# A change to a kernel

A Trainium2 kernel in raw Bass for eight cores. Each change is traced through the code before it is run; then its result is given, and at the end why.

## The inputs

From the reference program:

~~~python
kernel_name = 'mk_lm_tower_d1_tok_ids2048_r4_8c0732'
~~~

The reference program's inputs, by name, type and shape, before any split over the cores:

~~~text
x: int32 [8, 256]
L0_tok_emb: float32 [12500, 75]
L0_tok_W: float32 [75, 512]
L0_tok_b: float32 [512]
L0_attn_Wq: float32 [512, 512]
L0_attn_Wk: float32 [512, 512]
L0_attn_Wv: float32 [512, 512]
L0_attn_Wo: float32 [512, 512]
L0_attn_lambda_q1: float32 [16]
L0_attn_lambda_k1: float32 [16]
L0_attn_lambda_q2: float32 [16]
L0_attn_lambda_k2: float32 [16]
L0_attn_subln_weight: float32 [32]
L0_ffn_w13: float32 [2816, 512]
L0_ffn_w2: float32 [512, 1408]
L0_ffn_norm_w: float32 [1408]
~~~

## The kernel

This version passes the check below. Parts that the changes do not touch are left out, as marked.

~~~python
import numpy as np
import concourse.bass as bass
from concourse import mybir
from concourse.alu_op_type import AluOpType as ALU
from contextlib import ExitStack
F32 = mybir.dt.float32
F32R = mybir.dt.float32r
BF16 = mybir.dt.bfloat16
I32 = mybir.dt.int32
ACT = mybir.ActivationFunctionType
AX = mybir.AxisListType
CORES = 8
T, D, E = 256, 512, 75
H, HD = 16, 16
VD = 2 * HD
F = 1408
P = 128
KD = D // P
KF = F // P
TT = T // P
HC = P // VD
NCH = H // HC
SR = 3 * VD
UNITS = TT * H
PAIRS = UNITS // 2
HH = H // 2
NORM_W = HH * VD
LAMBDA_INIT = 0.8 - 0.6 * float(np.exp(-0.3 * 12))
EPS = 1e-5
ROUND = 1.5 * 2.0 ** 23
CHUNKS = [(0, 512), (512, 512), (1024, 384)]
NC = len(CHUNKS)
HALF_BLOCKS = [range(KD // 2), range(KD // 2, KD)]
WARM_UPS = [9, 10, 3]
KEEP_UPS = 4
BUSY_PAIRS = (0, 7, 8, 10, 13, 14, 15)
SLOTS = 6
IQ_HALVES = [(0, 6), (6, KF)]
W2_PIECES = [(0, 3), (3, 6), (6, 9), (9, KF)]
VAR, RSTD, AMAX, SCALE, INV, MS, RMS, AMAX2, SCALE2, INV2 = range(10)
def schedule():
    jobs = [("WU", 0), ("VT", 0), ("EM", 0), ("EM", 1), ("WU", 1), ("LN", 0), ("LN", 1), ("XT", 0), ("XT", 1)]
    jobs += [("QK", 0), ("LM", 0), ("QK", 1), ("FS", 0), ("FS", 1), ("QK", 2), ("FS", 2), ("FS", 3), ("QK", 3), ("LM", 1)]
    jobs += [("FL", n) for n in range(4)]
    middle = {
        7: [("N1", (0, 0))], 8: [("N2", (0, 0))], 9: [("N3", (0, 0))], 10: [("AC", (0, 0))],
        11: [("NS", (0, 1)), ("N2", (0, 1))], 12: [("N3", (0, 1))], 13: [("AC", (0, 1))],
    }
    end = {
        0: [("V", (0, 0))], 1: [("V", (0, 1)), ("V", (1, 0))], 2: [("V", (1, 1))], 6: [("FS", 4), ("FS", 5), ("FL", 4)],
        7: [("NS", (0, 0))], 8: [("FL", 5), ("FS", 6), ("FS", 7), ("FL", 6), ("FL", 7)], 9: [("AT", (0, 0))],
        10: [("WO", (0, 0)), ("N1", (0, 1)), ("FS", 8), ("FS", 9), ("FL", 8)], 11: [("WO", (0, 1)), ("FL", 9)],
        12: [("AT", (0, 1)), ("FS", 10), ("FS", 11), ("FL", 10), ("FL", 11)], 13: [("WO", (0, 2)), ("WO", (0, 3))],
        15: [("N1", (1, 0)), ("L1", 0)], 16: [("NS", (1, 0)), ("N2", (1, 0)), ("F2", 0), ("L2", 0), ("F3", 0)], 17: [("N3", (1, 0)), ("L3", 0), ("AT", (1, 0))],
    }
    jobs += [("S", 0)]
    for t in range(PAIRS + 3):
        units = [u for u in (2 * t, 2 * t + 1) if u < UNITS]
        mixed = 1 <= t <= PAIRS
        jobs += [("S", u + 1) for u in units if u + 1 < UNITS]
        if units:
            jobs += [("MAX", units[0])]
        if mixed:
            jobs += [("RS", t - 1)]
        if units:
            jobs += [("MAX", units[1])]
        jobs += middle.get(t, [])
        if mixed:
            jobs += [("RT", t - 1), ("MIX", t - 1)]
        jobs += [("EXP", u) for u in units]
        if 2 <= t < PAIRS + 2:
            jobs += [("DT", t - 2)]
        if 3 <= t:
            jobs += [("AV", t - 3)]
        jobs += end.get(t, [])
    jobs += [("AC", (1, 0)), ("N1", (1, 1)), ("NS", (1, 1)), ("QT", 0), ("WO", (1, 0)), ("WO", (1, 1)), ("U1", (0, 0)), ("N2", (1, 1)), ("F2", 1),
             ("N3", (1, 1)), ("AT", (1, 1)), ("AC", (1, 1)), ("F3", 1), ("G1", (0, 0)), ("WO", (1, 2)), ("WO", (1, 3)), ("F2", 2),
             ("U3", (0, 0)), ("U1", (0, 1)), ("L1", 1), ("F3", 2), ("G1", (0, 1)), ("U3", (0, 1)), ("L2", 1), ("G2", (0, 0)), ("G3", (0, 0)), ("U1", (0, 2)), ("L3", 1), ("F2", 3), ("F3", 3),
             ("QT", 1), ("U3", (0, 2)), ("G1", (0, 2)), ("U1", (1, 0)), ("U3", (1, 0)), ("G2", (0, 1)), ("G2", (0, 2)), ("G3", (0, 1)), ("G3", (0, 2)),
             ("GA", (0, 0)), ("GA", (0, 1)), ("G1", (1, 0)), ("U1", (1, 1)), ("U3", (1, 1)), ("GA", (0, 2)), ("I1", 0), ("G1", (1, 1)),
             ("G2", (1, 0)), ("G3", (1, 0)), ("I2", (0, 0)), ("U1", (1, 2)), ("U3", (1, 2)), ("G1", (1, 2)),
             ("G2", (1, 1)), ("G3", (1, 1)), ("GA", (1, 0)), ("I2", (0, 1)), ("IT", (0, 0)), ("G2", (1, 2)), ("G3", (1, 2)), ("GA", (1, 1)),
             ("IT", (0, 1)), ("WU", 2), ("DN", (0, 0)), ("DN", (0, 1)), ("I1", 1),
             ("I2", (1, 0)), ("I2", (1, 1)), ("IT", (1, 0)), ("IT", (1, 1)), ("DN", (1, 0)), ("DN", (1, 1)), ("Y", 0), ("Y", 1)]
    return jobs
SCHEDULE = schedule()
PE_KINDS = ("VT", "EM", "XT", "QK", "V", "S", "DT", "AV", "AT", "WO", "QT", "U1", "U3", "IT", "DN")
FIXED_BANKS = {
    ("VT", 0): 6, ("EM", 0): 7, ("EM", 1): 6, ("XT", 0): 7, ("XT", 1): 6,
    ("V", 0): 6, ("V", 1): 7,
    ("AT", (0, 0)): 6, ("AT", (0, 1)): 6, ("WO", 0): 7, ("QT", 0): 6,
    ("AT", (1, 0)): 6, ("AT", (1, 1)): 3, ("WO", 1): 7, ("QT", 1): 3,
    ("U1", (0, 0)): 0, ("U3", (0, 0)): 1, ("U1", (0, 1)): 2, ("U3", (0, 1)): 6, ("U1", (0, 2)): 0, ("U3", (0, 2)): 1,
# ... lines 94 to 96 left out
BANK_OF_STAGE = {"AC": "AT", "G1": "U1", "G2": "U3", "L1": "WO", "Y": "DN"}
def banks_of(kind, n):
    if kind in BANK_OF_STAGE:
        return [FIXED_BANKS[BANK_OF_STAGE[kind], n]]
    if kind in ("S", "MAX", "EXP"):
        return [n % 3]
    if kind == "QK":
        return [(0, 4), (1, 5), (2, 3), (4, 5)][n]
    if kind == "DT":
        return [3]
    if kind == "AV":
        return [4 + (n // (HH // 2)) % 2]
    if kind in ("V", "WO", "DN"):
        return [FIXED_BANKS[kind, n[0]]]
    return [FIXED_BANKS[kind, n]] if (kind, n) in FIXED_BANKS else []
def half_of_pair(p):
    return divmod(p // (HH // 2), 2)
def need(eng, sem, value):
    if value > 0:
        eng.wait_ge(sem, value)
class Steps:
    def __init__(self, eng, sem):
        self.eng, self.sem, self.done = eng, sem, 0
    def __call__(self, ins):
        self.done += 1
        ins.then_inc(self.sem, 1)
        self.eng.wait_ge(self.sem, self.done)
def overlay(nc, first, then):
    def size(tensors):
        return sum(int(np.prod(shape[1:])) * mybir.dt.size(dt) for _, shape, dt in tensors)
    with ExitStack() as held:
        early = [held.enter_context(nc.sbuf_tensor(*x)) for x in first]
    rest = size(first) - size(then)
    if rest > 0:
        then = then + [(f"after_{then[-1][0]}", [P, rest // mybir.dt.size(F32)], F32)]
    return early, [nc.sbuf_tensor(*x) for x in then]
def build(nc, ids, emb, tok_w, tok_b, wq_t, wk_t, wv_t, wo_t, lams, subln, w13_t, w2_t, norm_w, out):
    scratch = nc.dram_tensor("qk_parts", (NCH, P, 4, T), F32, kind="Internal").ap()
    with ExitStack() as ctx:
        def sb(name, shape, dt=F32):
            return ctx.enter_context(nc.sbuf_tensor(name, shape, dt))
        def laid(first, then):
            early, late = overlay(nc, first, then)
            return early, [ctx.enter_context(x) for x in late]
        def sem(name):
            return ctx.enter_context(nc.semaphore(name))
        (w13_raw,), (w13_lo,) = laid([("w13_raw", [P, KD, 2 * F], F32)], [("w13_lo", [P, KD, 2 * F], F32R)])
        w13_hi = sb("w13_hi", [P, KD, 2 * F], F32R)
        (k_stack, q_stack), (w2_hi, iq, iq_t, inner_1, q_t_1, _) = laid(
            [("k_stack", [P, H, 2 * T], F32R), ("q_stack", [P, H, P], F32R)],
            [("w2_hi", [P, KF, D], F32R), ("iq", [P, F], BF16), ("iq_t", [P, KF, P], F32R), ("inner_1", [P, F], F32), ("q_t_1", [P, KD, P], F32R)])
        with ExitStack() as held:
            wqkv = held.enter_context(nc.sbuf_tensor("wqkv", [P, 3, KD, D], F32))
        with ExitStack() as held:
            w2_raw = held.enter_context(nc.sbuf_tensor("w2_raw", [P, KF, D], F32))
        w2_lo = sb("w2_lo", [P, KF, D], F32R)
        a_t = sb("a_t", [P, KD, P])
        (emb_w, x, vecs, vec_t), (probs, d_t, attn) = laid(
            [("emb_w", [E + 1, D], F32), ("x", [P, TT, D], F32), ("vecs", [P, TT, E], F32), ("vec_t", [E + 1, TT, P], F32)],
            [("probs", [P, SLOTS, 2, T], F32), ("d_t", [P, 2, 2, TT, P], F32), ("attn", [P, H, VD], F32)])
        (x_t, qk_parts), (inv_sum, ssq, rms, col, sum_sq, amax_3, q, relu, gated_0, q_t, _) = laid(
            [("x_t", [P, KD, T], F32), ("qk_parts_sb", [P, 2, 4, T], F32R)],
            [("inv_sum", [P, TT, H], F32), ("ssq", [P, TT, H], F32), ("rms", [P, TT, H], F32), ("ffn_col", [P, TT, 10], F32),
             ("sum_sq", [P, TT, NC], F32), ("amax_3", [P, TT, NC], F32), ("q", [P, D], BF16), ("relu", [P, 512], F32),
             ("gated", [P, F], F32), ("q_t", [P, KD, P], F32R)])
# ... lines 162 to 166 left out
        wo = sb("wo", [P, KD, D])
# ... lines 168 to 170 left out
        ident, ident_b = sb("ident", [P, P]), sb("ident_b", [P, P], BF16)
# ... lines 172 to 177 left out
        lam_in, lam_p = sb("lam_in", [P, 4, HD]), sb("lam_p", [P, 2, HD])
        lam_s, lam_e, neg_lam = sb("lam_s", [P, 2]), sb("lam_e", [P, 2]), sb("neg_lam", [P, 1])
        subln_col = sb("subln_col", [P, 1])
        bank = [ctx.enter_context(nc.psum_tensor(f"bank{n}", [P, 512], F32)) for n in range(8)]
        inner_of = [gated_0[:, :], inner_1[:, :]]
        squares = [bank[4 + half][:, NORM_W:2 * NORM_W].rearrange("p (h e) -> p h e", h=HH) for half in range(2)]
        idx_in, gathered, emb_w_in = sem("idx_in"), [sem("gathered0"), sem("gathered1")], sem("emb_w_in")
        w_in = [sem(f"w_in{n}") for n in range(4)]
        lam_in_ok, norm_in = sem("lam_in_ok"), sem("norm_in")
        w13_in, w2_in = [sem(f"w13_in{n}") for n in range(2 * NC)], [sem(f"w2_in{n}") for n in range(len(W2_PIECES))]
        ident_zero, ident_ok, ident_b_ok, memsets = sem("ident_zero"), sem("ident_ok"), sem("ident_b_ok"), sem("memsets")
        stack_zero = sem("stack_zero")
        lam_sums, lam_exp, lam_ok = sem("lam_sums"), sem("lam_exp"), sem("lam_ok")
        vec_turned, vec_t_ok, emb_done, h_ok = sem("vec_turned"), sem("vec_t_ok"), sem("emb_done"), sem("h_ok")
        var_ok, rstd_ok, x_ok, x_turned, x_t_ok = sem("var_ok"), sem("rstd_ok"), sem("x_ok"), sem("x_turned"), sem("x_t_ok")
        qk_done, qk_hi_ok, qk_lo_ok = sem("qk_done"), sem("qk_hi_ok"), sem("qk_lo_ok")
        qk_stored, stacked = [sem(f"qk_stored{c}") for c in range(NCH)], [[sem(f"stacked{i}{c}") for c in range(NCH)] for i in range(TT)]
        first_q_stacked = sem("first_q_stacked")
        v_done, v_ok = sem("v_done"), sem("v_ok")
        scored, max_ok, exp_ok, mixed_ok = sem("scored"), sem("max_ok"), sem("exp_ok"), sem("mixed_ok")
        rs_ok, rt_ok = sem("rs_ok"), sem("rt_ok")
# ... lines 199 to 209 left out
        def w13_piece(w, n):
            c0, w_ = CHUNKS[n // 2]
            return w[:, :, (n % 2) * F + c0:(n % 2) * F + c0 + w_]
        def w13_part(w, n):
            return w13_piece(w, n // 2)[:, (n % 2) * (KD // 2):(n % 2 + 1) * (KD // 2), :]
        def parts_of(c):
            return scratch[c].rearrange("(h s) x t -> x s h t", h=HC)
        def q_rows(r, c):
            return q_stack[r * VD:(r + 1) * VD, c * HC:(c + 1) * HC, :].bitcast(F32)
        block = ctx.enter_context(nc.Block())
        @block.sync
        def _(sp):
            sp.dma_start(idx[:, :], ids).then_inc(idx_in, 16)
            sp.dma_start(emb_w[0:E, :], tok_w).then_inc(emb_w_in, 16)
            sp.dma_start(emb_w[E:E + 1, :], tok_b).then_inc(emb_w_in, 16)
            for i in range(TT):
                sp.wait_ge(gathered[i], 16)
            for n, src in enumerate((wq_t, wk_t, wv_t)):
                sp.dma_start(wqkv[:, n, :, :], src.rearrange("(k p) e -> p k e", p=P)).then_inc(w_in[n], 16)
            for r in range(P // VD):
                sp.dma_start(subln_col[r * VD:(r + 1) * VD, :], subln).then_inc(lam_in_ok, 16)
            for n, lv in enumerate(lams):
                sp.dma_start(lam_in[:, n, :], lv.partition_broadcast(P)).then_inc(lam_in_ok, 16)
            def load_w13(n):
                sp.dma_start(w13_piece(w13_raw, n), w13_piece(w13_t.rearrange("(k p) f -> p k f", p=P), n)).then_inc(w13_in[n], 16)
            def load_q(i, c):
                for r, part in enumerate((0, 0, 2)):
                    sp.dma_start(q_rows(r, c), parts_of(c)[part][:, :, i * P:(i + 1) * P]).then_inc(stacked[i][c], 16)
            def load_k(c):
                for r, part in enumerate((1, 3, 1)):
                    for a in range(2):
                        rows = slice(r * VD + a * HD, r * VD + (a + 1) * HD)
                        sp.dma_start(k_stack[rows, c * HC:(c + 1) * HC, a * T:(a + 1) * T].bitcast(F32),
                                     parts_of(c)[part, a * HD:(a + 1) * HD]).then_inc(stacked[0][c], 16)
            def load_w2(n):
                k0, k1 = W2_PIECES[n]
                sp.dma_start(w2_raw[:, k0:k1, :], w2_t.rearrange("(k p) d -> p k d", p=P)[:, k0:k1, :]).then_inc(w2_in[n], 16)
            for n in range(2):
                load_w13(n)
            def store_parts(c):
                sp.wait_ge(qk_lo_ok, 2 * (c + 1))
                sp.dma_start(scratch[c], qk_parts[:, c % 2, :, :].bitcast(F32)).then_inc(qk_stored[c], 16)
            store_parts(0)
            sp.wait_ge(stack_zero, 1)
            for c in range(NCH):
                if c + 1 < NCH:
                    store_parts(c + 1)
                sp.wait_ge(qk_stored[c], 16)
                if c > 0:
                    load_q(0, c)
                load_k(c)
            for c in range(NCH):
                sp.wait_ge(scored, (c + 1) * HC)
                load_q(1, c)
                load_w13(2 + c)
                if c == 0:
                    sp.dma_start(wo[:, :, :], wo_t.rearrange("(k p) e -> p k e", p=P)).then_inc(w_in[3], 16)
            sp.dma_start(norm_b[:, :], norm_w.partition_broadcast(P)).then_inc(norm_in, 16)
            sp.wait_ge(qk_done, 2 * NCH)
            sp.wait_ge(v_done, TT)
            for n in range(len(W2_PIECES)):
                load_w2(n)
            for i in range(TT):
                sp.wait_ge(y_ok, i + 1)
                sp.dma_start(out[i * P:(i + 1) * P, :], h[:, i, :]).then_inc(y_stored[i], 16)
            for i in range(TT):
                sp.wait_ge(y_stored[i], 16)
        @block.gpsimd
        def _(pool):
            pool.memset(ident[:, :], 0.0).then_inc(ident_zero, 1)
            pool.wait_ge(ident_zero, 1)
            pool.affine_select(out=ident[:, :], in_=ident[:, :], compare_op=ALU.not_equal, fill=1.0,
                               base=0, pattern=[[-1, P]], channel_multiplier=1).then_inc(ident_ok, 1)
            pool.wait_ge(idx_in, 16)
            for i in range(TT):
                pool.indirect_dma_start(out=vecs[:, i, :], out_offset=None, in_=emb,
                                        in_offset=bass.IndirectOffsetOnAxis(ap=idx[:, i:i + 1], axis=0)).then_inc(gathered[i], 16)
            pool.wait_ge(ident_ok, 1)
            pool.tensor_copy(ident_b[:, :], ident[:, :]).then_inc(ident_b_ok, 1)
            pool.wait_ge(memsets, 1)
            def rsqrt(dst, src, n, ready, level, done):
                pool.wait_ge(ready, level)
                pool.tensor_tensor(dst, src, minus_half[:, 0:n], ALU.pow).then_inc(done, 1)
            for kind, n in SCHEDULE:
                if kind == "LN":
                    rsqrt(rstd[:, n:n + 1], var_eps[:, n:n + 1], 1, var_ok, n + 1, rstd_ok)
                elif kind == "N2":
                    i, half = n
                    heads = slice(half * HH, (half + 1) * HH)
                    rsqrt(rms[:, i, heads], ssq[:, i, heads], HH, ssq_ok, 2 * i + half + 1, rms_ok)
                elif kind == "L1":
                    rsqrt(col[:, n, RSTD:RSTD + 1], col[:, n, VAR:VAR + 1], 1, var2_ok, n + 1, rstd2_ok)
                elif kind == "I1":
                    rsqrt(col[:, n, RMS:RMS + 1], col[:, n, MS:MS + 1], 1, ms_ok, n + 1, rms2_ok)
                elif kind == "QK" and n == 0:
                    pool.wait_ge(qk_stored[0], 16)
                    for r, part in enumerate((0, 0, 2)):
                        pool.dma_start(q_rows(r, 0), parts_of(0)[part][:, :, 0:P]).then_inc(first_q_stacked, 16)
                elif kind == "FL":
                    pool.wait_ge(w13_hi_ok[n % 2], n // 2 + 1)
                    pool.tensor_tensor(w13_part(w13_lo, n), w13_part(w13_raw, n), w13_part(w13_hi, n).bitcast(F32),
                                       ALU.subtract).then_inc(w13_lo_ok, 1)
                elif kind == "F3":
                    k0, k1 = W2_PIECES[n]
                    pool.wait_ge(w2_hi_ok[n % 2], n // 2 + 1)
                    pool.tensor_tensor(w2_lo[:, k0:k1, :], w2_raw[:, k0:k1, :], w2_hi[:, k0:k1, :].bitcast(F32),
                                       ALU.subtract).then_inc(w2_lo_ok, 1)
                elif kind == "G3" and n[0] == 0:
                    c0, w = CHUNKS[n[1]]
                    if n[1] == 0:
                        pool.wait_ge(norm_in, 16)
                    pool.wait_ge(sums_ok, n[1] + 1)
                    pool.tensor_tensor(gated_0[:, c0:c0 + w], gated_0[:, c0:c0 + w], norm_b[:, c0:c0 + w], ALU.mult).then_inc(inner_ok, 1)
                elif kind == "G3" and n[1] < NC - 1:
                    c0, w = CHUNKS[n[1]]
                    pool.wait_ge(gated_ok, NC + n[1] + 1)
                    pool.tensor_tensor(inner_1[:, c0:c0 + w], gated_of[1][:, c0:c0 + w], norm_b[:, c0:c0 + w], ALU.mult).then_inc(inner_ok, 1)
        @block.scalar
        def _(act):
            activation = nc.scalar.activation
            for kind, n in SCHEDULE:
                b = [bank[k] for k in banks_of(kind, n)]
                if kind == "VT":
                    act.wait_ge(vec_turned, 1)
                    act.wait_ge(memsets, 2)
                    activation(vec_t[0:E, :, :], b[0][0:E, 0:T].rearrange("p (i t) -> p i t", i=TT), ACT.Copy).then_inc(vec_t_ok, 1)
                elif kind == "EM":
                    act.wait_ge(emb_done, n + 1)
                    activation(h[:, n, :], b[0][:, :], ACT.Copy, scale=float(np.sqrt(np.float32(D)))).then_inc(h_ok, 1)
                elif kind == "XT":
                    act.wait_ge(x_turned, n + 1)
                    activation(x_t[:, :, n * P:(n + 1) * P], b[0][:, :].rearrange("p (k t) -> p k t", k=KD), ACT.Copy).then_inc(x_t_ok, 1)
                elif kind == "QK":
                    act.wait_ge(qk_done, 2 * n + 1)
                    if n >= 2:
                        act.wait_ge(qk_stored[n - 2], 16)
                    activation(qk_parts[:, n % 2, 0, :], b[0][:, 0:T], ACT.Copy, scale=HD ** -0.5).then_inc(qk_hi_ok, 1)
                    act.wait_ge(qk_done, 2 * n + 2)
                    activation(qk_parts[:, n % 2, 1, :], b[1][:, 0:T], ACT.Copy).then_inc(qk_hi_ok, 1)
                elif kind == "V" and n[1] == 1:
                    act.wait_ge(v_done, n[0] + 1)
                    activation(v[:, n[0], :], b[0][:, :], ACT.Copy).then_inc(v_ok, 1)
                elif kind == "LM" and n == 1:
                    act.wait_ge(lam_sums, 1)
                    activation(lam_e[:, :], lam_s[:, :], ACT.Exp).then_inc(lam_exp, 1)
                elif kind == "EXP":
                    act.wait_ge(max_ok, n + 1)
                    if n == 0:
                        act.wait_ge(x_turned, TT)
                    need(act, d_turned, (n - SLOTS) // 2 + 1)
                    for a in range(2):
                        activation(probs[:, n % SLOTS, a, :], b[0][:, a * T:(a + 1) * T], ACT.Exp, bias=neg_max[:, n, a:a + 1],
                                   accum_out=sums[:, n, a:a + 1]).then_inc(exp_ok, 1)
                elif kind == "DT":
                    act.wait_ge(d_turned, n + 1)
                    need(act, av_done, n - 1)
                    activation(d_t[:, n % 2, :, :, :], b[0][:, :].rearrange("p (u j t) -> p u j t", u=2, j=TT), ACT.Copy).then_inc(d_t_ok, 1)
                elif kind == "NS":
                    i, half = n
# ... lines 369 to 395 left out
                elif kind == "G3":
                    i, c = n
                    c0, w = CHUNKS[c]
                    act.wait_ge(gated_ok, NC * i + c + 1)
                    activation(relu_of[(NC * i + c) % 2][:, 0:w], gated_of[i][:, c0:c0 + w], ACT.Square,
                               accum_out=sum_sq[:, i, c:c + 1]).then_inc(sums_ok, 1)
                elif kind == "I2":
                    i, half = n
# ... lines 404 to 406 left out
                    if n == (0, 0):
                        act.wait_ge(scored, UNITS)
                    activation(iq[:, k0 * P:k1 * P], inner_of[i][:, k0 * P:k1 * P], ACT.Copy, bias=-ROUND).then_inc(iq_ok, 1)
                elif kind == "IT":
                    i, half = n
# ... lines 412 to 414 left out
                    activation(iq_t[:, k0:k1, :], b[0][:, :].bitcast(BF16)[:, 0:(k1 - k0) * P].rearrange("p (k t) -> p k t", t=P),
                               ACT.Copy).then_inc(iq_t_ok, 1)
                elif kind == "FS" and n % 2 == 0:
                    act.wait_ge(w13_in[n // 2], 16)
                    activation(w13_part(w13_hi, n), w13_part(w13_raw, n), ACT.Copy).then_inc(w13_hi_ok[0], 1)
                elif kind == "F2" and n % 2 == 0:
                    k0, k1 = W2_PIECES[n]
                    act.wait_ge(w2_in[n], 16)
                    act.wait_ge(scored, H + k1)
                    activation(w2_hi[:, k0:k1, :], w2_raw[:, k0:k1, :], ACT.Copy).then_inc(w2_hi_ok[0], 1)
        @block.vector
        def _(dve):
            vec = nc.vector
            step = Steps(dve, dve_step)
            vec.memset(minus_half[:, :], -0.5).then_inc(memsets, 1)
            vec.memset(vec_t[:, :, :], 1.0).then_inc(memsets, 1)
            vec.memset(k_stack[:, :, :].bitcast(F32), 0.0).then_inc(stack_zero, 1)
            def c_(i, k):
                return col[:, i, k:k + 1]
            def mean_variance(i):
                step(vec.bn_stats(stats[:, i, :], h[:, i, :]))
                step(vec.bn_aggr(mv[:, i, :], stats[:, i, :]))
            for kind, n in SCHEDULE:
                b = [bank[k] for k in banks_of(kind, n)]
                if kind == "LN":
                    dve.wait_ge(h_ok, n + 1)
                    mean_variance(n)
                    vec.tensor_scalar(var_eps[:, n:n + 1], mv[:, n, 1:2], EPS, None, ALU.add).then_inc(var_ok, 1)
                    dve.wait_ge(rstd_ok, n + 1)
                    vec.tensor_scalar(x[:, n, :], h[:, n, :], mv[:, n, 0:1], rstd[:, n:n + 1], ALU.subtract, ALU.mult).then_inc(x_ok, 1)
                elif kind == "QK":
                    dve.wait_ge(qk_hi_ok, 2 * n + 1)
                    vec.scalar_tensor_tensor(out=qk_parts[:, n % 2, 2, :], in0=b[0][:, 0:T], scalar=HD ** -0.5,
                                             in1=qk_parts[:, n % 2, 0, :].bitcast(F32), op0=ALU.mult, op1=ALU.subtract).then_inc(qk_lo_ok, 1)
                    dve.wait_ge(qk_hi_ok, 2 * n + 2)
                    vec.tensor_tensor(qk_parts[:, n % 2, 3, :], b[1][:, 0:T], qk_parts[:, n % 2, 1, :].bitcast(F32),
                                      ALU.subtract).then_inc(qk_lo_ok, 1)
                elif kind == "LM" and n == 0:
                    dve.wait_ge(lam_in_ok, 16 * (len(lams) + P // VD))
                    step(vec.tensor_tensor(lam_p[:, :, :], lam_in[:, 0:4:2, :], lam_in[:, 1:4:2, :], ALU.mult))
                    vec.tensor_reduce(lam_s[:, :], lam_p[:, :, :], AX.X, ALU.add).then_inc(lam_sums, 1)
                    vec.tensor_scalar(subln_col[:, :], subln_col[:, :], 1.0 - LAMBDA_INIT, None, ALU.mult).then_inc(lam_ok, 1)
                elif kind == "LM":
                    dve.wait_ge(lam_exp, 1)
                    step(vec.tensor_tensor(neg_lam[:, :], lam_e[:, 1:2], lam_e[:, 0:1], ALU.subtract))
                    step(vec.tensor_scalar(neg_lam[:, :], neg_lam[:, :], -LAMBDA_INIT, None, ALU.add))
                elif kind == "MAX":
                    dve.wait_ge(scored, n + 1)
                    vec.tensor_reduce(neg_max[:, n, :], b[0][:, :].rearrange("p (a t) -> p a t", a=2), AX.X, ALU.max,
                                      negate=True).then_inc(max_ok, 1)
                elif kind == "RS":
                    dve.wait_ge(exp_ok, 4 * (n + 1))
                    us = slice(2 * n, 2 * n + 2)
                    vec.reciprocal(ratio[:, us], sums[:, us, 1]).then_inc(rs_ok, 1)
                elif kind == "RT":
                    dve.wait_ge(rs_ok, n + 1)
                    us = slice(2 * n, 2 * n + 2)
                    vec.scalar_tensor_tensor(out=ratio[:, us], in0=sums[:, us, 0], scalar=neg_lam[:, 0:1], in1=ratio[:, us],
                                             op0=ALU.mult, op1=ALU.mult).then_inc(rt_ok, 1)
                elif kind == "MIX":
                    dve.wait_ge(rt_ok, n + 1)
# ... lines 476 to 535 left out
                elif kind == "I1":
                    dve.wait_ge(sums_ok, NC * (n + 1))
                    step(vec.tensor_reduce(c_(n, MS), sum_sq[:, n, :], AX.X, ALU.add))
                    vec.tensor_scalar(c_(n, MS), c_(n, MS), 1.0 / F, EPS, ALU.mult, ALU.add).then_inc(ms_ok, 1)
                    step(vec.tensor_reduce(c_(n, AMAX2), amax_3[:, n, :], AX.X, ALU.max))
                    dve.wait_ge(rms2_ok, n + 1)
                    step(vec.tensor_scalar(c_(n, AMAX2), c_(n, AMAX2), c_(n, RMS), 1e-5, ALU.mult, ALU.max))
                    step(vec.reciprocal(c_(n, SCALE2), c_(n, AMAX2)))
                    vec.tensor_scalar(c_(n, INV2), c_(n, AMAX2), 1.0 / 127.0, None, ALU.mult)
                    step(vec.tensor_scalar(c_(n, SCALE2), c_(n, SCALE2), 127.0, c_(n, RMS), ALU.mult, ALU.mult))
                elif kind == "I2":
# ... lines 547 to 549 left out
                    step(vec.tensor_scalar(part, part, c_(i, SCALE2), 127.0, ALU.mult, ALU.min))
                    vec.tensor_scalar(part, part, -128.0, ROUND, ALU.max, ALU.add).then_inc(biased2_ok, 1)
                elif kind == "FS" and n % 2 == 1:
                    dve.wait_ge(w13_in[n // 2], 16)
                    vec.tensor_copy(w13_part(w13_hi, n), w13_part(w13_raw, n)).then_inc(w13_hi_ok[1], 1)
                elif kind == "F2" and n % 2 == 1:
                    k0, k1 = W2_PIECES[n]
                    dve.wait_ge(w2_in[n], 16)
                    dve.wait_ge(scored, H + k1)
                    vec.tensor_copy(w2_hi[:, k0:k1, :], w2_raw[:, k0:k1, :]).then_inc(w2_hi_ok[1], 1)
                elif kind == "Y":
                    dve.wait_ge(down_done, n + 1)
                    vec.scalar_tensor_tensor(out=h[:, n, :], in0=b[0][:, :], scalar=c_(n, INV2), in1=h[:, n, :],
                                             op0=ALU.mult, op1=ALU.add).then_inc(y_ok, 1)
        @block.tensor
        def _(pe):
            matmul, transpose = nc.tensor.matmul, nc.tensor.transpose
            def freed(kind, n):
                return {"VT": lambda: (vec_t_ok, 1), "EM": lambda: (h_ok, n + 1), "XT": lambda: (x_t_ok, n + 1),
                        "QK": lambda: (qk_lo_ok, 2 * (n + 1)), "V": lambda: (v_ok, n[0] + 1), "S": lambda: (exp_ok, 2 * (n + 1)),
                        "DT": lambda: (d_t_ok, n + 1), "AV": lambda: (ssq_ok, n // (HH // 2) + 1),
                        "AT": lambda: (a_t_ok, 2 * n[0] + n[1] + 1), "WO": lambda: (var2_ok, n[0] + 1), "QT": lambda: (q_t_ok, n + 1),
                        "U1": lambda: (relu_ok, NC * n[0] + n[1] + 1),
                        "U3": lambda: (gated_ok, NC * n[0] + n[1] + 1), "IT": lambda: (iq_t_ok, 2 * n[0] + n[1] + 1),
                        "DN": lambda: (y_ok, n[0] + 1)}[kind]()
            holder = {}
            for kind, n in SCHEDULE:
# ... lines 577 to 579 left out
                for k in banks_of(kind, n):
                    held = holder.get(k)
                    same_sum = held and kind == held[0] and (kind == "AV" and half_of_pair(n) == half_of_pair(held[1])
                                                             or kind in ("V", "WO", "DN") and n[0] == held[1][0])
                    if held and not same_sum:
                        pe.wait_ge(*freed(*held))
                    holder[k] = (kind, n)
                if kind == "WU":
                    if 0 in holder:
                        pe.wait_ge(*freed(*holder[0]))
                    pe.wait_ge(ident_ok, 1)
                    for _ in range(WARM_UPS[n]):
                        matmul(bank[0][:, 0:P], ident[:, :], ident[:, :], start=True, stop=True)
                elif kind == "VT":
                    pe.wait_ge(ident_ok, 1)
                    for i in range(TT):
                        pe.wait_ge(gathered[i], 16)
                        last = transpose(b[0][0:E, i * P:(i + 1) * P], vecs[:, i, :], ident[:, :])
                    last.then_inc(vec_turned, 1)
                elif kind == "EM":
                    pe.wait_ge(vec_t_ok, 1)
                    pe.wait_ge(emb_w_in, 32)
                    matmul(b[0][:, :], vec_t[:, n, :], emb_w[:, :], start=True, stop=True).then_inc(emb_done, 1)
                elif kind == "XT":
                    pe.wait_ge(x_ok, n + 1)
                    for k in range(KD):
                        last = transpose(b[0][:, k * P:(k + 1) * P], x[:, n, k * P:(k + 1) * P], ident[:, :])
                    last.then_inc(x_turned, 1)
                elif kind == "QK":
                    pe.wait_ge(x_t_ok, TT)
                    for a in range(2):
                        pe.wait_ge(w_in[a], 16)
                        for k in range(KD):
                            last = matmul(b[a][:, 0:T], wqkv[:, a, k, n * P:(n + 1) * P], x_t[:, k, :],
                                          start=(k == 0), stop=(k == KD - 1))
                        last.then_inc(qk_done, 1)
                elif kind == "V":
                    pe.wait_ge(w_in[2], 16)
                    i, half = n
                    for k in HALF_BLOCKS[half]:
                        last = matmul(b[0][:, :], x_t[:, k, i * P:(i + 1) * P], wqkv[:, 2, k, :], start=(k == 0), stop=(k == KD - 1))
                    if half == 1:
                        last.then_inc(v_done, 1)
                elif kind == "S":
                    i, hd = divmod(n, H)
                    if hd % HC == 0:
                        pe.wait_ge(stacked[i][hd // HC], 16 * (6 if n == 0 else 9 if i == 0 else 3))
                        if n == 0:
                            pe.wait_ge(first_q_stacked, 16 * 3)
                    matmul(b[0][:, :], q_stack[0:SR, hd, :], k_stack[0:SR, hd, :], start=True, stop=True).then_inc(scored, 1)
                elif kind == "DT":
                    for s in range(2):
                        u = 2 * n + s
                        pe.wait_ge(mixed_ok, u + 1)
                        for j in range(TT):
                            last = transpose(b[0][:, (s * TT + j) * P:(s * TT + j + 1) * P], probs[:, u % SLOTS, 0, j * P:(j + 1) * P], ident[:, :])
                    last.then_inc(d_turned, 1)
                elif kind == "AV":
                    pe.wait_ge(d_t_ok, n + 1)
                    pe.wait_ge(v_ok, TT)
                    pe.wait_ge(w13_hi_ok[0], 1)
                    for _ in range(KEEP_UPS if n not in BUSY_PAIRS else 0):
                        matmul(b[0][:, NORM_W:2 * NORM_W], w13_hi[:, 0, 0:P], w13_hi[:, 0, 0:NORM_W], start=True, stop=True)
# ... lines 643 to 649 left out
                elif kind == "AT":
                    i, half = n
                    pe.wait_ge(attn_ok, 2 * i + half + 1)
                    flat = attn[:, :, :].rearrange("p h e -> p (h e)")
                    for k in range(2):
# ... lines 655 to 699 left out
def kernel(**inputs):
# ... lines 701 to 715 left out
    d = {k: nc.dram_tensor(k, v.shape, mybir.dt.from_np(v.dtype), kind="ExternalInput").ap() for k, v in of_core[0].items()}
    out = nc.dram_tensor("h_out", (T, D), F32, kind="ExternalOutput").ap()
# ... lines 718 to 722 left out
~~~

## The check

Each version is built for the chip and then run in the instruction-level simulator with its race detector on. The run must end, and the outputs must be finite and agree with the reference within bounds. A version can fail by a data race, a semaphore race, a deadlock, NaN or inf, wrong values, a read of memory that it has not written, or a refusal by the build. The simulator fills memory that was never written with NaN and refuses most reads of bytes that still belong to an earlier tile. The race detector takes semaphore waits and drains, with what follows from them, as order. Queue order serves between TensorE's matmuls and transposes, except in the row-tile case below; on another engine it does not order a compute instruction's write after an earlier compute instruction's read, whatever the distance. It also counts as data races, when nothing orders them, two engines on one PSUM bank and 32-partition quadrant, reads included; two matmuls from different row tiles of one tiling mode into one bank and quadrant; and two Pool instructions in which different Q7 cores both read or both write the same 16 partitions, the cores being counted from each operand's start partition. A wait on an engine's compute instruction covers its earlier compute instructions. Most reads of SBUF or PSUM bytes last written under another tensor's name are refused, padding included.

## Change 1, to the kernel above

~~~diff
--- before.py
+++ after.py
@@ -40,14 +40,13 @@
 VAR, RSTD, AMAX, SCALE, INV, MS, RMS, AMAX2, SCALE2, INV2 = range(10)
 def schedule():
     jobs = [("WU", 0), ("VT", 0), ("EM", 0), ("EM", 1), ("WU", 1), ("LN", 0), ("LN", 1), ("XT", 0), ("XT", 1)]
-    jobs += [("QK", 0), ("LM", 0), ("QK", 1), ("FS", 0), ("FS", 1), ("QK", 2), ("FS", 2), ("FS", 3), ("QK", 3), ("LM", 1)]
-    jobs += [("FL", n) for n in range(4)]
+    jobs += [("QK", 0), ("LM", 0), ("QK", 1), ("LM", 1)]
     middle = {
         7: [("N1", (0, 0))], 8: [("N2", (0, 0))], 9: [("N3", (0, 0))], 10: [("AC", (0, 0))],
         11: [("NS", (0, 1)), ("N2", (0, 1))], 12: [("N3", (0, 1))], 13: [("AC", (0, 1))],
     }
     end = {
-        0: [("V", (0, 0))], 1: [("V", (0, 1)), ("V", (1, 0))], 2: [("V", (1, 1))], 6: [("FS", 4), ("FS", 5), ("FL", 4)],
+        0: [("V", (0, 0)), ("V", (0, 1))], 1: [("QK", 2), ("V", (1, 0))], 2: [("V", (1, 1))], 3: [("QK", 3), ("FS", 0), ("FS", 1)], 4: [("FS", 2), ("FS", 3), ("FL", 0), ("FL", 1)], 5: [("FL", 2), ("FL", 3)], 6: [("FS", 4), ("FS", 5), ("FL", 4)],
         7: [("NS", (0, 0))], 8: [("FL", 5), ("FS", 6), ("FS", 7), ("FL", 6), ("FL", 7)], 9: [("AT", (0, 0))],
         10: [("WO", (0, 0)), ("N1", (0, 1)), ("FS", 8), ("FS", 9), ("FL", 8)], 11: [("WO", (0, 1)), ("FL", 9)],
         12: [("AT", (0, 1)), ("FS", 10), ("FS", 11), ("FL", 10), ("FL", 11)], 13: [("WO", (0, 2)), ("WO", (0, 3))],
@@ -87,7 +86,7 @@
 PE_KINDS = ("VT", "EM", "XT", "QK", "V", "S", "DT", "AV", "AT", "WO", "QT", "U1", "U3", "IT", "DN")
 FIXED_BANKS = {
     ("VT", 0): 6, ("EM", 0): 7, ("EM", 1): 6, ("XT", 0): 7, ("XT", 1): 6,
-    ("V", 0): 6, ("V", 1): 7,
+    ("V", 0): 3, ("V", 1): 6,
     ("AT", (0, 0)): 6, ("AT", (0, 1)): 6, ("WO", 0): 7, ("QT", 0): 6,
     ("AT", (1, 0)): 6, ("AT", (1, 1)): 3, ("WO", 1): 7, ("QT", 1): 3,
     ("U1", (0, 0)): 0, ("U3", (0, 0)): 1, ("U1", (0, 1)): 2, ("U3", (0, 1)): 6, ("U1", (0, 2)): 0, ("U3", (0, 2)): 1,
@@ -101,7 +100,7 @@
     if kind in ("S", "MAX", "EXP"):
         return [n % 3]
     if kind == "QK":
-        return [(0, 4), (1, 5), (2, 3), (4, 5)][n]
+        return [(4, 5), (6, 7), (4, 5), (7, 5)][n]
     if kind == "DT":
         return [3]
     if kind == "AV":
@@ -131,7 +130,6 @@
         then = then + [(f"after_{then[-1][0]}", [P, rest // mybir.dt.size(F32)], F32)]
     return early, [nc.sbuf_tensor(*x) for x in then]
 def build(nc, ids, emb, tok_w, tok_b, wq_t, wk_t, wv_t, wo_t, lams, subln, w13_t, w2_t, norm_w, out):
-    scratch = nc.dram_tensor("qk_parts", (NCH, P, 4, T), F32, kind="Internal").ap()
     with ExitStack() as ctx:
         def sb(name, shape, dt=F32):
             return ctx.enter_context(nc.sbuf_tensor(name, shape, dt))
@@ -142,8 +140,8 @@
             return ctx.enter_context(nc.semaphore(name))
         (w13_raw,), (w13_lo,) = laid([("w13_raw", [P, KD, 2 * F], F32)], [("w13_lo", [P, KD, 2 * F], F32R)])
         w13_hi = sb("w13_hi", [P, KD, 2 * F], F32R)
-        (k_stack, q_stack), (w2_hi, iq, iq_t, inner_1, q_t_1, _) = laid(
-            [("k_stack", [P, H, 2 * T], F32R), ("q_stack", [P, H, P], F32R)],
+        (k_split, q_all), (w2_hi, iq, iq_t, inner_1, q_t_1) = laid(
+            [("k_split", [P, NCH, 2, T], F32), ("q_all", [P, NCH, T], F32)],
             [("w2_hi", [P, KF, D], F32R), ("iq", [P, F], BF16), ("iq_t", [P, KF, P], F32R), ("inner_1", [P, F], F32), ("q_t_1", [P, KD, P], F32R)])
         with ExitStack() as held:
             wqkv = held.enter_context(nc.sbuf_tensor("wqkv", [P, 3, KD, D], F32))
@@ -154,8 +152,8 @@
         (emb_w, x, vecs, vec_t), (probs, d_t, attn) = laid(
             [("emb_w", [E + 1, D], F32), ("x", [P, TT, D], F32), ("vecs", [P, TT, E], F32), ("vec_t", [E + 1, TT, P], F32)],
             [("probs", [P, SLOTS, 2, T], F32), ("d_t", [P, 2, 2, TT, P], F32), ("attn", [P, H, VD], F32)])
-        (x_t, qk_parts), (inv_sum, ssq, rms, col, sum_sq, amax_3, q, relu, gated_0, q_t, _) = laid(
-            [("x_t", [P, KD, T], F32), ("qk_parts_sb", [P, 2, 4, T], F32R)],
+        (x_t,), (inv_sum, ssq, rms, col, sum_sq, amax_3, q, relu, gated_0, q_t) = laid(
+            [("x_t", [P, KD, T], F32)],
             [("inv_sum", [P, TT, H], F32), ("ssq", [P, TT, H], F32), ("rms", [P, TT, H], F32), ("ffn_col", [P, TT, 10], F32),
              ("sum_sq", [P, TT, NC], F32), ("amax_3", [P, TT, NC], F32), ("q", [P, D], BF16), ("relu", [P, 512], F32),
              ("gated", [P, F], F32), ("q_t", [P, KD, P], F32R)])
@@ -178,6 +176,7 @@
         lam_in, lam_p = sb("lam_in", [P, 4, HD]), sb("lam_p", [P, 2, HD])
         lam_s, lam_e, neg_lam = sb("lam_s", [P, 2]), sb("lam_e", [P, 2]), sb("neg_lam", [P, 1])
         subln_col = sb("subln_col", [P, 1])
+        half_mask = sb("half_mask", [P, 2])
         bank = [ctx.enter_context(nc.psum_tensor(f"bank{n}", [P, 512], F32)) for n in range(8)]
         inner_of = [gated_0[:, :], inner_1[:, :]]
         squares = [bank[4 + half][:, NORM_W:2 * NORM_W].rearrange("p (h e) -> p h e", h=HH) for half in range(2)]
@@ -186,13 +185,11 @@
         lam_in_ok, norm_in = sem("lam_in_ok"), sem("norm_in")
         w13_in, w2_in = [sem(f"w13_in{n}") for n in range(2 * NC)], [sem(f"w2_in{n}") for n in range(len(W2_PIECES))]
         ident_zero, ident_ok, ident_b_ok, memsets = sem("ident_zero"), sem("ident_ok"), sem("ident_b_ok"), sem("memsets")
-        stack_zero = sem("stack_zero")
+        masked = sem("masked")
         lam_sums, lam_exp, lam_ok = sem("lam_sums"), sem("lam_exp"), sem("lam_ok")
         vec_turned, vec_t_ok, emb_done, h_ok = sem("vec_turned"), sem("vec_t_ok"), sem("emb_done"), sem("h_ok")
         var_ok, rstd_ok, x_ok, x_turned, x_t_ok = sem("var_ok"), sem("rstd_ok"), sem("x_ok"), sem("x_turned"), sem("x_t_ok")
-        qk_done, qk_hi_ok, qk_lo_ok = sem("qk_done"), sem("qk_hi_ok"), sem("qk_lo_ok")
-        qk_stored, stacked = [sem(f"qk_stored{c}") for c in range(NCH)], [[sem(f"stacked{i}{c}") for c in range(NCH)] for i in range(TT)]
-        first_q_stacked = sem("first_q_stacked")
+        qk_done, q_all_ok, k_split_ok = sem("qk_done"), sem("q_all_ok"), sem("k_split_ok")
         v_done, v_ok = sem("v_done"), sem("v_ok")
         scored, max_ok, exp_ok, mixed_ok = sem("scored"), sem("max_ok"), sem("exp_ok"), sem("mixed_ok")
         rs_ok, rt_ok = sem("rs_ok"), sem("rt_ok")
@@ -212,10 +209,6 @@
             return w[:, :, (n % 2) * F + c0:(n % 2) * F + c0 + w_]
         def w13_part(w, n):
             return w13_piece(w, n // 2)[:, (n % 2) * (KD // 2):(n % 2 + 1) * (KD // 2), :]
-        def parts_of(c):
-            return scratch[c].rearrange("(h s) x t -> x s h t", h=HC)
-        def q_rows(r, c):
-            return q_stack[r * VD:(r + 1) * VD, c * HC:(c + 1) * HC, :].bitcast(F32)
         block = ctx.enter_context(nc.Block())
         @block.sync
         def _(sp):
@@ -232,38 +225,14 @@
                 sp.dma_start(lam_in[:, n, :], lv.partition_broadcast(P)).then_inc(lam_in_ok, 16)
             def load_w13(n):
                 sp.dma_start(w13_piece(w13_raw, n), w13_piece(w13_t.rearrange("(k p) f -> p k f", p=P), n)).then_inc(w13_in[n], 16)
-            def load_q(i, c):
-                for r, part in enumerate((0, 0, 2)):
-                    sp.dma_start(q_rows(r, c), parts_of(c)[part][:, :, i * P:(i + 1) * P]).then_inc(stacked[i][c], 16)
-            def load_k(c):
-                for r, part in enumerate((1, 3, 1)):
-                    for a in range(2):
-                        rows = slice(r * VD + a * HD, r * VD + (a + 1) * HD)
-                        sp.dma_start(k_stack[rows, c * HC:(c + 1) * HC, a * T:(a + 1) * T].bitcast(F32),
-                                     parts_of(c)[part, a * HD:(a + 1) * HD]).then_inc(stacked[0][c], 16)
             def load_w2(n):
                 k0, k1 = W2_PIECES[n]
                 sp.dma_start(w2_raw[:, k0:k1, :], w2_t.rearrange("(k p) d -> p k d", p=P)[:, k0:k1, :]).then_inc(w2_in[n], 16)
             for n in range(2):
                 load_w13(n)
-            def store_parts(c):
-                sp.wait_ge(qk_lo_ok, 2 * (c + 1))
-                sp.dma_start(scratch[c], qk_parts[:, c % 2, :, :].bitcast(F32)).then_inc(qk_stored[c], 16)
-            store_parts(0)
-            sp.wait_ge(stack_zero, 1)
-            for c in range(NCH):
-                if c + 1 < NCH:
-                    store_parts(c + 1)
-                sp.wait_ge(qk_stored[c], 16)
-                if c > 0:
-                    load_q(0, c)
-                load_k(c)
-            for c in range(NCH):
-                sp.wait_ge(scored, (c + 1) * HC)
-                load_q(1, c)
-                load_w13(2 + c)
-                if c == 0:
-                    sp.dma_start(wo[:, :, :], wo_t.rearrange("(k p) e -> p k e", p=P)).then_inc(w_in[3], 16)
+            sp.dma_start(wo[:, :, :], wo_t.rearrange("(k p) e -> p k e", p=P)).then_inc(w_in[3], 16)
+            for n in range(2, 2 * NC):
+                load_w13(n)
             sp.dma_start(norm_b[:, :], norm_w.partition_broadcast(P)).then_inc(norm_in, 16)
             sp.wait_ge(qk_done, 2 * NCH)
             sp.wait_ge(v_done, TT)
@@ -301,10 +270,6 @@
                     rsqrt(col[:, n, RSTD:RSTD + 1], col[:, n, VAR:VAR + 1], 1, var2_ok, n + 1, rstd2_ok)
                 elif kind == "I1":
                     rsqrt(col[:, n, RMS:RMS + 1], col[:, n, MS:MS + 1], 1, ms_ok, n + 1, rms2_ok)
-                elif kind == "QK" and n == 0:
-                    pool.wait_ge(qk_stored[0], 16)
-                    for r, part in enumerate((0, 0, 2)):
-                        pool.dma_start(q_rows(r, 0), parts_of(0)[part][:, :, 0:P]).then_inc(first_q_stacked, 16)
                 elif kind == "FL":
                     pool.wait_ge(w13_hi_ok[n % 2], n // 2 + 1)
                     pool.tensor_tensor(w13_part(w13_lo, n), w13_part(w13_raw, n), w13_part(w13_hi, n).bitcast(F32),
@@ -341,11 +306,7 @@
                     activation(x_t[:, :, n * P:(n + 1) * P], b[0][:, :].rearrange("p (k t) -> p k t", k=KD), ACT.Copy).then_inc(x_t_ok, 1)
                 elif kind == "QK":
                     act.wait_ge(qk_done, 2 * n + 1)
-                    if n >= 2:
-                        act.wait_ge(qk_stored[n - 2], 16)
-                    activation(qk_parts[:, n % 2, 0, :], b[0][:, 0:T], ACT.Copy, scale=HD ** -0.5).then_inc(qk_hi_ok, 1)
-                    act.wait_ge(qk_done, 2 * n + 2)
-                    activation(qk_parts[:, n % 2, 1, :], b[1][:, 0:T], ACT.Copy).then_inc(qk_hi_ok, 1)
+                    activation(q_all[:, n, :], b[0][:, 0:T], ACT.Copy, scale=HD ** -0.5).then_inc(q_all_ok, 1)
                 elif kind == "V" and n[1] == 1:
                     act.wait_ge(v_done, n[0] + 1)
                     activation(v[:, n[0], :], b[0][:, :], ACT.Copy).then_inc(v_ok, 1)
@@ -420,7 +381,7 @@
                 elif kind == "F2" and n % 2 == 0:
                     k0, k1 = W2_PIECES[n]
                     act.wait_ge(w2_in[n], 16)
-                    act.wait_ge(scored, H + k1)
+                    act.wait_ge(scored, UNITS)
                     activation(w2_hi[:, k0:k1, :], w2_raw[:, k0:k1, :], ACT.Copy).then_inc(w2_hi_ok[0], 1)
         @block.vector
         def _(dve):
@@ -428,7 +389,8 @@
             step = Steps(dve, dve_step)
             vec.memset(minus_half[:, :], -0.5).then_inc(memsets, 1)
             vec.memset(vec_t[:, :, :], 1.0).then_inc(memsets, 1)
-            vec.memset(k_stack[:, :, :].bitcast(F32), 0.0).then_inc(stack_zero, 1)
+            dve.wait_ge(ident_ok, 1)
+            vec.tensor_reduce(half_mask[:, :], ident[:, :].rearrange("p (b a s) -> p a b s", b=P // VD, a=2), AX.XY, ALU.add).then_inc(masked, 1)
             def c_(i, k):
                 return col[:, i, k:k + 1]
             def mean_variance(i):
@@ -443,12 +405,10 @@
                     dve.wait_ge(rstd_ok, n + 1)
                     vec.tensor_scalar(x[:, n, :], h[:, n, :], mv[:, n, 0:1], rstd[:, n:n + 1], ALU.subtract, ALU.mult).then_inc(x_ok, 1)
                 elif kind == "QK":
-                    dve.wait_ge(qk_hi_ok, 2 * n + 1)
-                    vec.scalar_tensor_tensor(out=qk_parts[:, n % 2, 2, :], in0=b[0][:, 0:T], scalar=HD ** -0.5,
-                                             in1=qk_parts[:, n % 2, 0, :].bitcast(F32), op0=ALU.mult, op1=ALU.subtract).then_inc(qk_lo_ok, 1)
-                    dve.wait_ge(qk_hi_ok, 2 * n + 2)
-                    vec.tensor_tensor(qk_parts[:, n % 2, 3, :], b[1][:, 0:T], qk_parts[:, n % 2, 1, :].bitcast(F32),
-                                      ALU.subtract).then_inc(qk_lo_ok, 1)
+                    dve.wait_ge(masked, 1)
+                    dve.wait_ge(qk_done, 2 * n + 2)
+                    for a in range(2):
+                        vec.tensor_scalar(k_split[:, n, a, :], b[1][:, 0:T], half_mask[:, a:a + 1], None, ALU.mult).then_inc(k_split_ok, 1)
                 elif kind == "LM" and n == 0:
                     dve.wait_ge(lam_in_ok, 16 * (len(lams) + P // VD))
                     step(vec.tensor_tensor(lam_p[:, :, :], lam_in[:, 0:4:2, :], lam_in[:, 1:4:2, :], ALU.mult))
@@ -555,7 +515,7 @@
                 elif kind == "F2" and n % 2 == 1:
                     k0, k1 = W2_PIECES[n]
                     dve.wait_ge(w2_in[n], 16)
-                    dve.wait_ge(scored, H + k1)
+                    dve.wait_ge(scored, UNITS)
                     vec.tensor_copy(w2_hi[:, k0:k1, :], w2_raw[:, k0:k1, :]).then_inc(w2_hi_ok[1], 1)
                 elif kind == "Y":
                     dve.wait_ge(down_done, n + 1)
@@ -566,7 +526,7 @@
             matmul, transpose = nc.tensor.matmul, nc.tensor.transpose
             def freed(kind, n):
                 return {"VT": lambda: (vec_t_ok, 1), "EM": lambda: (h_ok, n + 1), "XT": lambda: (x_t_ok, n + 1),
-                        "QK": lambda: (qk_lo_ok, 2 * (n + 1)), "V": lambda: (v_ok, n[0] + 1), "S": lambda: (exp_ok, 2 * (n + 1)),
+                        "QK": lambda: (k_split_ok, 2 * (n + 1)), "V": lambda: (v_ok, n[0] + 1), "S": lambda: (exp_ok, 2 * (n + 1)),
                         "DT": lambda: (d_t_ok, n + 1), "AV": lambda: (ssq_ok, n // (HH // 2) + 1),
                         "AT": lambda: (a_t_ok, 2 * n[0] + n[1] + 1), "WO": lambda: (var2_ok, n[0] + 1), "QT": lambda: (q_t_ok, n + 1),
                         "U1": lambda: (relu_ok, NC * n[0] + n[1] + 1),
@@ -583,6 +543,8 @@
                                                              or kind in ("V", "WO", "DN") and n[0] == held[1][0])
                     if held and not same_sum:
                         pe.wait_ge(*freed(*held))
+                        if held[0] == "QK":
+                            pe.wait_ge(q_all_ok, held[1] + 1)
                     holder[k] = (kind, n)
                 if kind == "WU":
                     if 0 in holder:
@@ -622,11 +584,11 @@
                         last.then_inc(v_done, 1)
                 elif kind == "S":
                     i, hd = divmod(n, H)
-                    if hd % HC == 0:
-                        pe.wait_ge(stacked[i][hd // HC], 16 * (6 if n == 0 else 9 if i == 0 else 3))
-                        if n == 0:
-                            pe.wait_ge(first_q_stacked, 16 * 3)
-                    matmul(b[0][:, :], q_stack[0:SR, hd, :], k_stack[0:SR, hd, :], start=True, stop=True).then_inc(scored, 1)
+                    c, rows = hd // HC, slice(hd % HC * VD, (hd % HC + 1) * VD)
+                    pe.wait_ge(q_all_ok, c + 1)
+                    pe.wait_ge(k_split_ok, 2 * (c + 1))
+                    matmul(b[0][:, :], q_all[rows, c, i * P:(i + 1) * P], k_split[rows, c, :, :].rearrange("p a t -> p (a t)"),
+                           start=True, stop=True).then_inc(scored, 1)
                 elif kind == "DT":
                     for s in range(2):
                         u = 2 * n + s
~~~

### Trace

1. Hunks in order.
- `schedule()`: FS 0-3 and FL 0-3 leave the preamble. QK 2 goes to `end[1]`; QK 3, FS 0, FS 1 go to `end[3]`; FS 2, FS 3, FL 0-3 go to `end[4]` and `end[5]`. V (0,1) goes to `end[0]`.
- Banks: V 0 moves to 3, V 1 to 6; QK becomes (4,5), (6,7), (4,5), (7,5).
- DRAM `scratch` is removed. `k_stack`/`q_stack` become `k_split`/`q_all`; `qk_parts` is removed; both fillers go. `half_mask` is added.
- Semaphores: `stack_zero`, `qk_hi_ok`, `qk_lo_ok`, `qk_stored`, `stacked`, `first_q_stacked` go; `masked`, `q_all_ok`, `k_split_ok` come.
- SP: stores and loads of parts are removed; wo, w13 pieces 2-5 and norm_b load without `scored` waits. Pool: the QK 0 loads are removed.
- ACT and DVE: new QK bodies, F2 waits for `scored` UNITS, mask reduce instead of memset.
- PE: `freed` for QK, an extra `q_all_ok` wait, and S from 32-partition slices.

2. Overlays. First group early: `k_split` 4*2*256*4 = 8192 plus `q_all` 4096 = 12288 bytes. Late: 22528 + 2816 + 5632 + 5632 + 2048 = 38656. `rest` is negative, so no filler is made, and five names unpack from five tensors. Second group: `x_t` 4096 against 384 + 80 + 24 + 24 + 1024 + 2048 + 5632 + 2048 = 11264; ten names from ten tensors. The footprints were 40960 and 12288, so both shrink.

3. Is `half_mask` right? `ident` viewed as `p (b a s) -> p a b s` with b=4, a=2, s=16, summed over b and s, gives 1 where (p mod 32)//16 equals a. Partition 0 gives (1,0), partition 16 gives (0,1), partition 127 gives (0,1). `dve.wait_ge(ident_ok, 1)` orders the read, and `dve.wait_ge(masked, 1)` orders the scalar use on the same engine, where the Trainium skill's VectorE page says queue order alone leaves a [P,1] statistic stale.

4. Operands of S. For n=0: `q_all[0:32, 0, 0:128]` and `k_split[0:32, 0]` flattened to [32, 512], fp32 on both sides, output 512 fp32 columns in one bank. For n=5: rows 32:64, c=1. For n=31: i=1, hd=15, rows 96:128, c=3, columns 128:256. Start partitions are 0/32/64/96 and match between the operands. Masked k zeroes the other 16 rows, so columns 0:256 and 256:512 are the two half-head products.

5. Can two row tiles meet in one bank? S 0 (rows 0) and S 3 (rows 96) share bank 0. The holder test makes S 3 wait for `exp_ok` >= 2, and both EXP 0 instructions follow S 0's `scored`. S 1 and S 2 go to banks 1 and 2. WU 1 in bank 0 before S 0 is covered: S 0 waits for `q_all_ok` >= 1, which follows QK 0's matmuls, later than WU 1. Closed by those waits.

6. QK bank handover.
- QK 0 takes 4,5 and QK 1 takes 6,7 (held by XT 1 and XT 0; `x_t_ok` waited).
- V 0 takes 3.
- At t=1 QK 2 finds QK 0 in 4,5: waits `k_split_ok` >= 2 and `q_all_ok` >= 1. V (1,0) finds QK 1 in bank 6: waits 4 and 2.
- DT 0 at t=2 finds V 0 in bank 3: waits `v_ok` >= 1.
- AV 0 at t=3 finds QK 2 in bank 4: waits 6 and 3.

ACT reads b[0] and DVE reads b[1], which are different banks. No conflict up to this point.

7. Are chunks ready for S? S 8 is issued at t=3 and needs `q_all_ok` >= 3 and `k_split_ok` >= 6; QK 2 is at the end of t=1. S 12 is issued at t=5; QK 3 stands at the end of t=3. List order is good on its own.

8. The moved FS jobs: who waits for `w13_hi`? PE in the AV branch, for every n: `pe.wait_ge(w13_hi_ok[0], 1)`. The wait is outside the `KEEP_UPS` loop, so `BUSY_PAIRS` containing 0 does not remove it. The even half is produced by ACT: `elif kind == "FS" and n % 2 == 0` ... `.then_inc(w13_hi_ok[0], 1)`. Before the change FS 0 stood in the preamble. Now the first FS is in `end[3]`.

9. Trip t=3 by hand, with units 6, 7 and t-2 = 1, t-3 = 0: S 7, S 8, MAX 6, RS 2, MAX 7, RT 2, MIX 2, EXP 6, EXP 7, DT 1, AV 0, QK 3, FS 0, FS 1. AV 0 is appended because `3 <= t`, and `end.get(3)` comes after it.
- PE: ..., DT 1, AV 0 (waits `w13_hi_ok[0]` >= 1), then QK 3.
- ACT: ..., DT 1, QK 3 (`act.wait_ge(qk_done, 2 * n + 1)`, that is 7), then FS 0.

10. Does anything break that ring? `qk_done` gains 2 per QK, so it stands at 6 after QK 0-2; the seventh increment is QK 3's a=0 group on PE, behind AV 0. `w13_hi_ok[0]` stands at 0 until FS 0 on ACT, behind QK 3. FS 1 on DVE raises `w13_hi_ok[1]`, a different semaphore, and DVE too is held at QK 3 by `qk_done` >= 8. Pool only reads `w13_hi_ok`. The printed FS branch is the only incrementer shown, and FS has no earlier place in `SCHEDULE`. Each engine runs its list in order, and on PE only LDWEIGHTS may be pulled ahead, with MATMULs staying in program order. PE waits for ACT and ACT waits for PE.

11. Could something fail sooner? Lines 577 to 579 are left out in the PE loop; they cannot take away the printed AV wait without skipping AV altogether. wo and norm_b now load early: `wo` is its own `sb`, while norm_b's allocation is not printed. EXP 0 still waits for `x_turned` >= TT before `probs` covers `x`. `inv_sum` and the others over `x_t` belong to later work: the first normalisation job is at t=7. Values up to t=3 are produced from written data.

12. Later places, briefly. F2 waits for `scored` >= 32, and S 31 is issued at t=15 before F2 0 at t=16, so `w2_hi` over `k_split`/`q_all` is guarded. WO 0 in bank 7 would wait for QK 3's `k_split_ok` 8. Neither is reached.

13. Weighing: the mask, the sliced matmuls, the overlays and the bank handovers hold as far as printed. The cycle AV 0 -> FS 0 -> ACT's QK 3 -> PE's QK 3 -> AV 0 is independent of timing and met on every schedule at t=3. No race or bad value is found ahead of it. The forecast is a deadlock in the fourth trip of the attention loop.

Verdict before the run: it deadlocks (chance of passing: 3 in 100).

### Result

The version deadlocked.

~~~text
DeadlockException: Deadlock detected!
simulate(): machine quiescent with 47 timeline(s) still parked — deadlock:
  core 0 I-1037: parked on SemWait { wait: SyncWait { sync_type: semaphore, id: 178, ant_name: Some("w13_hi_ok0"), wait_mode: sem_ge_imm, wait_value: Some(1), wait_reg: None }, receive_overhead_ns: 29 }
  core 0 I-110: parked on SemWait { wait: SyncWait { sync_type: semaphore, id: 178, ant_name: Some("w13_hi_ok0"), wait_mode: sem_ge_imm, wait_value: Some(1), wait_reg: None }, receive_overhead_ns: 35 }
[cut]
~~~

## Trying a fix

Steps 9 and 10 found this ring. The message's `w13_hi_ok0` waits for 1 fit PE's AV 0 and Pool's FL 0; it names no engines. FS 0 must precede QK 3 on ACT. Reordering `end[3]` supplies that and keeps both jobs in their trip.

~~~diff
--- before.py
+++ after.py
@@ -47,5 +47,5 @@
     }
     end = {
-        0: [("V", (0, 0)), ("V", (0, 1))], 1: [("QK", 2), ("V", (1, 0))], 2: [("V", (1, 1))], 3: [("QK", 3), ("FS", 0), ("FS", 1)], 4: [("FS", 2), ("FS", 3), ("FL", 0), ("FL", 1)], 5: [("FL", 2), ("FL", 3)], 6: [("FS", 4), ("FS", 5), ("FL", 4)],
+        0: [("V", (0, 0)), ("V", (0, 1))], 1: [("QK", 2), ("V", (1, 0))], 2: [("V", (1, 1))], 3: [("FS", 0), ("FS", 1), ("QK", 3)], 4: [("FS", 2), ("FS", 3), ("FL", 0), ("FL", 1)], 5: [("FL", 2), ("FL", 3)], 6: [("FS", 4), ("FS", 5), ("FL", 4)],
         7: [("NS", (0, 0))], 8: [("FL", 5), ("FS", 6), ("FS", 7), ("FL", 6), ("FL", 7)], 9: [("AT", (0, 0))],
         10: [("WO", (0, 0)), ("N1", (0, 1)), ("FS", 8), ("FS", 9), ("FL", 8)], 11: [("WO", (0, 1)), ("FL", 9)],
~~~

ACT now reaches FS 0 after DT 1, whose transposes PE issues before AV 0, and FS 0 itself waits only for `w13_in[0]`. AV 0 then passes, and QK 3 follows on PE, ACT and DVE. Counts, banks and storage stay as they were. S 12 still has QK 3 two trips ahead. The remaining risk is a later race or a wrong value in left-out lines that the deadlock hid. Chance of passing: 84 in 100.

The patched version passed the check.

The run confirms that FS 0 ahead of QK 3 on ACT breaks the ring; the patched version was not run on a chip. The patch cures the fault without an added wait. It gives up QK 3's place ahead of the splits: ACT's and DVE's copies of QK 3 now also stand behind `w13_in[0]`. "FS 0 must precede QK 3 on ACT" is too strong: QK 3 ahead of AV 0 on PE also opens the ring.

## Why change 1 failed

The rule comes from the code: Pool, ACT, DVE and PE each walk the same `SCHEDULE` in order (SP has its own list), so an increment must not stand behind something that needs its own waiter.

In the passing kernel the AV wait was safe, because FS 0 stood in the preamble and all four QK jobs came before the first S.

A chip would hang too: the Trainium skill's "Debugging Trainium Hangs" page names unsatisfiable semaphore waits as a usual cause, and the order is fixed by the code.

The trace in hindsight. No step needs correcting for this verdict. Steps 8 to 10 decided it, and recounting agrees, including 8 for DVE's QK 3 and the overlay totals 12288, 38656, 4096 and 11264.

Step 11 rests on left-out lines: 577 to 579, the allocation of `norm_b`, and whether MIX writes anything over `x_t` while QK 3 still has to read it. The patched version keeps the masks, sliced matmuls, overlays and banks, and QK 3 in its trip, so the check accepts those together. That does not settle them for the chip.

To carry over. When jobs move within one list that several engines walk in order, check each wait a job makes on another job's result, including waits that serve only keep-busy matmuls. The producer must be able to run before the waiter is served, with nothing ahead of it on its own engine that needs work queued behind that waiter.
